# A change to a kernel

A Trainium2 kernel in raw Bass. Each change is traced through the code before it is run; then its result is given, and at the end why.

## The inputs

The reference program's inputs, by name, type and shape:

~~~text
r_dense_features: float32 [512, 128]
ids: int32 [512, 26]
tbl_0: float32 [125000, 128]
tbl_1: float32 [1250, 128]
tbl_2: float32 [1250, 128]
tbl_3: float32 [12500, 128]
tbl_4: float32 [1250, 128]
tbl_5: float32 [12500, 128]
tbl_6: float32 [12500, 128]
tbl_7: float32 [1000, 128]
tbl_8: float32 [1250, 128]
tbl_9: float32 [1250, 128]
tbl_10: float32 [12500, 128]
tbl_11: float32 [1250, 128]
tbl_12: float32 [12500, 128]
tbl_13: float32 [12500, 128]
tbl_14: float32 [1000, 128]
tbl_15: float32 [12500, 128]
tbl_16: float32 [1250, 128]
tbl_17: float32 [1000, 128]
tbl_18: float32 [1250, 128]
tbl_19: float32 [1000, 128]
tbl_20: float32 [1000, 128]
tbl_21: float32 [12500, 128]
tbl_22: float32 [1000, 128]
tbl_23: float32 [1000, 128]
tbl_24: float32 [1000, 128]
tbl_25: float32 [1000, 128]
W_top1: float32 [607, 512]
b_top1: float32 [512]
W_top2: float32 [512, 256]
b_top2: float32 [256]
W_top3: float32 [256, 1]
~~~

## The kernel

This version passes the check below.

~~~python
import concourse.bass as bass
from concourse import mybir
from contextlib import ExitStack
BATCH = 512
D = 128
P = 128
ROWS = [125000, 1250, 1250, 12500, 1250, 12500, 12500, 1000, 1250, 1250, 12500, 1250, 12500,
        12500, 1000, 12500, 1250, 1000, 1250, 1000, 1000, 12500, 1000, 1000, 1000, 1000]
NUM_SPARSE = len(ROWS)
F = NUM_SPARSE + 1
H1, H2 = 512, 256
NT = BATCH // P
ONE_HOT = [7, 14, 17, 19, 20, 22, 23, 24]
GATHERED = [i for i in range(NUM_SPARSE) if i not in ONE_HOT]
ORDER = [0] + [i + 1 for i in ONE_HOT + GATHERED]
G0 = 1 + len(ONE_HOT)
KR = 125
C = ROWS[ONE_HOT[0]] // KR
GROUPS = [GATHERED[i:i + 4] for i in range(0, len(GATHERED), 4)]
NG = len(GATHERED)
AFTER_QUARTER = [[[0, 1], [2], [3, 4], []], [[0], [1], [2], []]]
Q = 32
SLOTS = 6
FOLDED = F - 1 - P // Q * SLOTS
G1 = 1 + FOLDED
NQ = 4
QS = P // NQ
PAIR = 2 * P
PARTS = SLOTS + 1
TABLE_RING = 3
SPLIT_RING = 3
OH_RING = 6
EARLY = list(range(len(ONE_HOT) % TABLE_RING * C * D // H1, (len(ONE_HOT) % TABLE_RING + 1) * C * D // H1))
LATE = [c for c in range(SLOTS) if c not in EARLY]
W1_ORDER = [SLOTS] + EARLY + LATE
ACT_CHUNKS = [[C - 1] if k % 2 == 0 else [3, C - 1] for k in range(len(ONE_HOT))]
def made_by_act(k, c):
    return sum(map(len, ACT_CHUNKS[:k])) + len([i for i in ACT_CHUNKS[k] if i < c])
def made_by_dve(k, c):
    return C * k + c - made_by_act(k, c)
def pair_rows():
    row = D
    for a in range(F):
        for b in range(a + 1, F):
            f, g = sorted((ORDER.index(a), ORDER.index(b)))
            if g < G1:
                yield F + f, g - 1, row
            else:
                yield Q * ((g - G1) // SLOTS) + f, (g - G1) % SLOTS, row
            row += 1
def dlrm_tower(nc, dense_t, idx_dram, oh_ids, tables, w1_dram, wd_dram, b1_dram, w2_dram, b2_dram, w3_dram, out):
    fp32 = mybir.dt.float32
    f32r = mybir.dt.float32r
    i32 = mybir.dt.int32
    ALU = mybir.AluOpType
    ACT = mybir.ActivationFunctionType
    ctx = ExitStack()
    with ctx:
        def sb(name, shape, dt=fp32):
            return ctx.enter_context(nc.sbuf_tensor(name, shape, dt))
        def sem(name):
            return ctx.enter_context(nc.semaphore(name))
        idx = sb("idx", [P, NT, NUM_SPARSE], i32)
        rows = sb("rows", [P, 2, NG, D])
        space = sb("space", [P, PARTS * H1])
        table = space[:, 0:TABLE_RING * C * D].rearrange("p (r n) -> p r n", r=TABLE_RING)
        w1 = space[:, :].rearrange("p (c n) -> p c n", c=PARTS)
        table_hi = sb("table_hi", [P, SPLIT_RING, C * D], f32r)
        table_lo = sb("table_lo", [P, SPLIT_RING, C * D], f32r)
        ids_all = sb("ids_all", [P, TABLE_RING, BATCH], i32)
        square = sb("square", [P, BATCH])
        one = sb("one", [P, 1])
        one_hot = sb("one_hot", [P, OH_RING, BATCH], f32r)
        row_no_i = sb("row_no_i", [P, C], i32)
        row_no = sb("row_no", [P, C])
        minus_row_no = sb("minus_row_no", [P, C])
        ident = sb("ident", [P, P])
        e_t = sb("e_t", [D, BATCH, Q])
        dense = sb("dense", [D, BATCH])
        dense_hi = sb("dense_hi", [D, BATCH], f32r)
        dense_lo = sb("dense_lo", [D, BATCH], f32r)
        z = sb("z", [P, SLOTS, P])
        z_hi = sb("z_hi", [P, SLOTS, PAIR], f32r)
        z_lo = sb("z_lo", [P, SLOTS, PAIR], f32r)
        w1_hi = sb("w1_hi", [P, PARTS, H1], f32r)
        w1_lo = sb("w1_lo", [P, PARTS, H1], f32r)
        w2 = sb("w2", [P, H1 // P, H2])
        w3 = sb("w3", [P, H2 // P])
        b1 = sb("b1", [P, H1 // P])
        b2 = sb("b2", [P, H2 // P])
        h1 = sb("h1", [P, H1 // P, PAIR])
        h2 = square[:, :].rearrange("p (m b) -> p m b", m=H2 // P)
        y = sb("y", [1, BATCH])
        ps = ctx.enter_context(nc.psum_tensor("ps", [P, 8 * 512], fp32))
        bank = ps[:, :].rearrange("p (k n) -> p k n", k=8)
        gram = ps[:, :].rearrange("p (k t n) -> p k t n", k=4, n=P)
        l1_bank = [4, 5, 0, 1]
        idx_in = sem("idx_in")
        dense_in = sem("dense_in")
        ids_in = [sem(f"ids_in{i}") for i in range(TABLE_RING)]
        table_in = [[sem(f"table_in{i}_{h}") for h in range(2)] for i in range(TABLE_RING)]
        w_in = sem("w_in")
        wd_in = sem("wd_in")
        w1_early = sem("w1_early")
        w1_late = sem("w1_late")
        rows_in = [[sem(f"rows_in{t}_{q}") for q in range(len(GROUPS))] for t in range(NT)]
        cleared = sem("cleared")
        ident_ready = sem("ident_ready")
        iota_ready = sem("iota_ready")
        row_no_ready = sem("row_no_ready")
        pad_ready = sem("pad_ready")
        z_cleared = sem("z_cleared")
        copies_ready = sem("copies_ready")
        folded_act = sem("folded_act")
        folded_dve = sem("folded_dve")
        dense_ready = sem("dense_ready")
        dense_hi_ready = sem("dense_hi_ready")
        dense_lo_ready = sem("dense_lo_ready")
        w1_summed = sem("w1_summed")
        w1_hi_ready = sem("w1_hi_ready")
        w1_lo_ready = sem("w1_lo_ready")
        hi_ready = sem("hi_ready")
        lo_ready = sem("lo_ready")
        squared = sem("squared")
        one_hot_dve = sem("one_hot_dve")
        one_hot_act = sem("one_hot_act")
        one_hot_used = sem("one_hot_used")
        transposed = sem("transposed")
        table_kept = sem("table_kept")
        kept_act = sem("kept_act")
        kept_dve = sem("kept_dve")
        gram_done = sem("gram_done")
        z_act = sem("z_act")
        z_dve = sem("z_dve")
        z_hi_act = sem("z_hi_act")
        z_hi_dve = sem("z_hi_dve")
        z_lo_ready = sem("z_lo_ready")
        h1_done = sem("h1_done")
        h1_act = sem("h1_act")
        h1_dve = sem("h1_dve")
        h2_done = sem("h2_done")
        h2_act = sem("h2_act")
        h2_dve = sem("h2_dve")
        y_done = sem("y_done")
        y_kept = sem("y_kept")
        stored = sem("stored")
        def half_cols(h):
            return slice(h * C // 2 * D, (h + 1) * C // 2 * D)
        def wait_groups(eng, n):
            eng.wait_ge(kept_act, (n + 1) // 2)
            if n >= 2:
                eng.wait_ge(kept_dve, n // 2)
        def group_places(t, q):
            f = G0 + 4 * q
            return e_t[:, t * P:(t + 1) * P, f:f + len(GROUPS[q])].rearrange("p b f -> p f b")
        def group_bank(t, q):
            k = q if t == 0 else 6 + (t * len(GROUPS) + q) % 2
            return bank[:, k, 0:P * len(GROUPS[q])].rearrange("p (f b) -> p f b", b=P)
        def take_interactions(copy, eng, folded, t, q, quadrants):
            i = NQ * t + q
            two_banks = gram[:, i % (2 * NQ) % 3, :, :]
            def take(s, j, rows, g0, n):
                b0 = QS * q + s
                return copy(z[Q * j:Q * j + rows, 0:n, b0:b0 + QS - 3:4].rearrange("p c t -> p t c"),
                            two_banks[Q * s:Q * s + rows, :, F * s + g0:F * s + g0 + n])
            for s in quadrants:
                take(s, 0, Q, 1, FOLDED).then_inc(folded, 1)
            for s in quadrants:
                for j in range(1, 4):
                    take(s, j, Q, G1 + SLOTS * j, SLOTS)
            if i == 0:
                eng.wait_ge(z_cleared, 1)
            eng.wait_ge(folded, len(quadrants) * (i + 1))
            for s in quadrants:
                last = take(s, 0, F, G1, SLOTS)
            return last
        def z_quarter(array, t, q, s0, s1):
            b0 = QS * q + (0 if array is z else t % 2 * P)
            return array[:, :, b0:b0 + QS].rearrange("p c (g s) -> p c g s", s=4)[:, :, :, s0:s1]
        block = ctx.enter_context(nc.Block())
        @block.sync
        def _(sp):
            sp.dma_start(idx[:], idx_dram).then_inc(idx_in, 16)
            for k, f in enumerate(ONE_HOT):
                slot = k % TABLE_RING
                src = tables[f].rearrange("(p c) d -> p (c d)", p=KR)
                if k >= TABLE_RING:
                    sp.wait_ge(one_hot_dve, made_by_dve(k - TABLE_RING + 1, 0))
                    sp.wait_ge(one_hot_act, made_by_act(k - TABLE_RING + 1, 0))
                sp.dma_start(ids_all[:, slot, :], oh_ids[k:k + 1, :].partition_broadcast(P)).then_inc(ids_in[slot], 16)
                if k >= TABLE_RING:
                    sp.wait_ge(hi_ready, 2 * (k - TABLE_RING + 1))
                    sp.wait_ge(lo_ready, 2 * (k - TABLE_RING + 1))
                for h in range(2):
                    cols = half_cols(h)
                    sp.dma_start(table[0:112, slot, cols], src[0:112, cols]).then_inc(table_in[slot][h], 16)
                    sp.dma_start(table[112:KR, slot, cols], src[112:KR, cols]).then_inc(table_in[slot][h], 16)
                if k == 0:
                    sp.dma_start(dense[:], dense_t).then_inc(dense_in, 16)
            sp.dma_start(w2[:], w2_dram).then_inc(w_in, 16)
            sp.dma_start(w3[:], w3_dram).then_inc(w_in, 16)
            sp.dma_start(b1[:], b1_dram).then_inc(w_in, 16)
            sp.dma_start(b2[:], b2_dram).then_inc(w_in, 16)
            sp.dma_start(w1[:, SLOTS, :], wd_dram[0]).then_inc(wd_in, 16)
            sp.dma_start(h1[:, 0:2, :].rearrange("p n b -> p (n b)"), wd_dram[1]).then_inc(wd_in, 16)
            sp.wait_ge(hi_ready, 2 * (len(ONE_HOT) - 2))
            sp.wait_ge(lo_ready, 2 * (len(ONE_HOT) - 2))
            sp.dma_start(w1[:, EARLY[0]:EARLY[-1] + 1, :], w1_dram[:, EARLY[0]:EARLY[-1] + 1, :]).then_inc(w1_early, 16)
            sp.wait_ge(hi_ready, 2 * len(ONE_HOT))
            sp.wait_ge(lo_ready, 2 * len(ONE_HOT))
            sp.dma_start(w1[:, LATE[0]:LATE[-1] + 1, :], w1_dram[:, LATE[0]:LATE[-1] + 1, :]).then_inc(w1_late, 16)
            sp.wait_ge(y_kept, NT // 2)
            sp.dma_start(out, y[:]).then_inc(stored, 16)
            sp.wait_ge(stored, 16)
        @block.gpsimd
        def _(pool):
            nc.gpsimd.iota(row_no_i[:], pattern=[[1, C]], base=0, channel_multiplier=C).then_inc(iota_ready, 1)
            nc.gpsimd.memset(ident[:], 0.0).then_inc(cleared, 1)
            pool.wait_ge(cleared, 1)
            nc.gpsimd.affine_select(out=ident[:], in_=ident[:], compare_op=ALU.not_equal, fill=1.0, base=0,
                                    pattern=[[-1, P]], channel_multiplier=1).then_inc(ident_ready, 1)
            pool.wait_ge(idx_in, 16)
            for t in range(NT):
                for n, f in enumerate(GATHERED):
                    if t >= 2 and n % 4 == 0:
                        pool.wait_ge(transposed, (t - 2) * len(GROUPS) + n // 4 + 1)
                    nc.gpsimd.indirect_dma_start(
                        out=rows[:, t % 2, n, :], out_offset=None, in_=tables[f],
                        in_offset=bass.IndirectOffsetOnAxis(ap=idx[:, t, f:f + 1], axis=0),
                    ).then_inc(rows_in[t][n // 4], 16)
        @block.vector
        def _(dve):
            nc.vector.memset(e_t[:, :, F + FOLDED:Q], 0.0).then_inc(pad_ready, 1)
            nc.vector.memset(z[0:Q, FOLDED:SLOTS, :], 0.0).then_inc(z_cleared, 1)
            dve.wait_ge(iota_ready, 1)
            nc.vector.tensor_copy(row_no[:], row_no_i[:]).then_inc(row_no_ready, 1)
            nc.vector.tensor_scalar(minus_row_no[:], row_no_i[:], -1.0, None, ALU.mult).then_inc(row_no_ready, 1)
            nc.vector.memset(one[:], 1.0).then_inc(row_no_ready, 1)
            dve.wait_ge(row_no_ready, 3)
            def table_rest(k, h):
                cols = half_cols(h)
                dve.wait_ge(hi_ready, 2 * k + h + 1)
                if k >= SPLIT_RING:
                    dve.wait_ge(one_hot_used, C * (k - SPLIT_RING + 1))
                nc.vector.tensor_tensor(table_lo[0:KR, k % SPLIT_RING, cols], table[0:KR, k % TABLE_RING, cols],
                                        table_hi[0:KR, k % SPLIT_RING, cols].bitcast(fp32), ALU.subtract
                                        ).then_inc(lo_ready, 1)
            for k in range(len(ONE_HOT)):
                for c in range(C):
                    if k == 0 and c == 2:
                        table_rest(0, 0)
                    if c == 3:
                        table_rest(k, 1)
                    if c == C - 1 and k + 1 < len(ONE_HOT):
                        table_rest(k + 1, 0)
                    if c in ACT_CHUNKS[k]:
                        continue
                    if c == 0:
                        dve.wait_ge(ids_in[k % TABLE_RING], 16 * (k // TABLE_RING + 1))
                    n = C * k + c
                    if n >= OH_RING:
                        dve.wait_ge(one_hot_used, n - OH_RING + 1)
                    nc.vector.tensor_scalar(one_hot[0:KR, n % OH_RING, :], ids_all[0:KR, k % TABLE_RING, :],
                                            row_no[0:KR, c:c + 1], None, ALU.is_equal).then_inc(one_hot_dve, 1)
            def keep_groups(t, qs):
                for q in qs:
                    n = t * len(GROUPS) + q
                    if n % 2:
                        dve.wait_ge(transposed, n + 1)
                        nc.vector.tensor_copy(group_places(t, q), group_bank(t, q)).then_inc(kept_dve, 1)
            def z_rest(i):
                def quarter(array):
                    return z_quarter(array, i // NQ, i % NQ, 0, 4)
                dve.wait_ge(z_hi_dve, i + 1)
                dve.wait_ge(z_hi_act, i + 1)
                nc.vector.tensor_tensor(quarter(z_lo), quarter(z), quarter(z_hi).bitcast(fp32), ALU.subtract
                                        ).then_inc(z_lo_ready, 1)
            keep_groups(0, range(len(GROUPS)))
            dve.wait_ge(dense_hi_ready, 1)
            nc.vector.tensor_tensor(dense_lo[:], dense[:], dense_hi[:].bitcast(fp32), ALU.subtract
                                    ).then_inc(dense_lo_ready, 1)
            dve.wait_ge(wd_in, 32)
            nc.vector.tensor_tensor(w1[:, SLOTS, :], w1[:, SLOTS, :], h1[:, 0:2, :].rearrange("p n b -> p (n b)"),
                                    ALU.add).then_inc(w1_summed, 1)
            def weights_rest(i):
                c = W1_ORDER[i]
                dve.wait_ge(w1_hi_ready, i + 1)
                nc.vector.tensor_tensor(w1_lo[:, c, :], w1[:, c, :], w1_hi[:, c, :].bitcast(fp32),
                                        ALU.subtract).then_inc(w1_lo_ready, 1)
            for i in range(1 + len(EARLY)):
                weights_rest(i)
            for t in range(NT):
                for q in range(NQ):
                    i = NQ * t + q
                    dve.wait_ge(gram_done, i + 1)
                    if i >= NQ:
                        dve.wait_ge(z_lo_ready, i - NQ + 1)
                    take_interactions(nc.vector.tensor_copy, dve, folded_dve, t, q, (0, 1)).then_inc(z_dve, 1)
                    dve.wait_ge(z_dve, i + 1)
                    nc.vector.tensor_copy(z_quarter(z_hi, t, q, 0, 2), z_quarter(z, t, q, 0, 2)).then_inc(z_hi_dve, 1)
                    if t < NT - 1:
                        keep_groups(t + 1, AFTER_QUARTER[t % 2][q])
                    if q or t % 2:
                        z_rest(i - 1)
                    if q == NQ - 1 and t % 2:
                        z_rest(i)
                    if 1 <= i < PARTS - len(EARLY):
                        weights_rest(i + len(EARLY))
                if t % 2 == 0:
                    continue
                u = t // 2
                if u == 0:
                    dve.wait_ge(w_in, 16 * 4)
                for n in (1, 3):
                    dve.wait_ge(h1_done, 4 * u + n + 1)
                    nc.vector.tensor_scalar(h1[:, n, :], bank[:, l1_bank[n], 0:PAIR], b1[:, n:n + 1], 0.0,
                                            ALU.add, ALU.max).then_inc(h1_dve, 1)
                if t < NT - 1:
                    keep_groups(t + 1, range(3, len(GROUPS)))
                dve.wait_ge(h2_done, 2 * u + 2)
                nc.vector.tensor_scalar(h2[:, 1, :], bank[:, 3, 0:PAIR], b2[:, 1:2], 0.0, ALU.add, ALU.max
                                        ).then_inc(h2_dve, 1)
        @block.scalar
        def _(act):
            def keep_table(k):
                act.wait_ge(one_hot_used, C * (k + 1))
                nc.scalar.copy(e_t[:, :, 1 + k], bank[:, 6 + k % 2, :]).then_inc(table_kept, 1)
            def round_table(k, h):
                cols = half_cols(h)
                act.wait_ge(table_in[k % TABLE_RING][h], 32 * (k // TABLE_RING + 1))
                if k >= SPLIT_RING:
                    act.wait_ge(one_hot_used, C * (k - SPLIT_RING + 1))
                nc.scalar.copy(table_hi[0:KR, k % SPLIT_RING, cols], table[0:KR, k % TABLE_RING, cols]
                               ).then_inc(hi_ready, 1)
            def make_one_hot(k, c, half):
                made = made_by_act(k, c)
                if c == ACT_CHUNKS[k][0]:
                    act.wait_ge(ids_in[k % TABLE_RING], 16 * (k // TABLE_RING + 1))
                if made:
                    act.wait_ge(one_hot_act, made)
                nc.scalar.activation(square[0:KR, :], ids_all[0:KR, k % TABLE_RING, :], ACT.Square,
                                     bias=minus_row_no[0:KR, c:c + 1]).then_inc(squared, 1)
                if k + 1 < len(ONE_HOT):
                    for h in half:
                        round_table(k + 1, h)
                n = C * k + c
                if n >= OH_RING:
                    act.wait_ge(one_hot_used, n - OH_RING + 1)
                act.wait_ge(squared, made + 1)
                nc.scalar.activation(one_hot[0:KR, n % OH_RING, :], square[0:KR, :], ACT.Relu,
                                     bias=one[0:KR, :], scale=-2.0).then_inc(one_hot_act, 1)
            round_table(0, 0)
            round_table(0, 1)
            act.wait_ge(row_no_ready, 3)
            for k in range(len(ONE_HOT)):
                halves = [[0, 1]] if len(ACT_CHUNKS[k]) == 1 else [[0], [1]]
                for c, half in zip(ACT_CHUNKS[k], halves):
                    make_one_hot(k, c, half)
                if k >= 1:
                    keep_table(k - 1)
                if k == 2:
                    act.wait_ge(dense_in, 16)
                    nc.scalar.copy(e_t[:, :, 0], dense[:]).then_inc(dense_ready, 1)
                    nc.scalar.copy(e_t[:, :, F], dense[:]).then_inc(copies_ready, 1)
                if k == 4:
                    nc.scalar.copy(dense_hi[:], dense[:]).then_inc(dense_hi_ready, 1)
                    act.wait_ge(table_kept, 1)
                    nc.scalar.copy(e_t[:, :, F + 1], e_t[:, :, 1]).then_inc(copies_ready, 1)
            def keep_groups(t, qs):
                for q in qs:
                    n = t * len(GROUPS) + q
                    if n % 2 == 0:
                        act.wait_ge(transposed, n + 1)
                        nc.scalar.copy(group_places(t, q), group_bank(t, q)).then_inc(kept_act, 1)
            keep_groups(0, range(len(GROUPS)))
            keep_table(len(ONE_HOT) - 1)
            def round_weights(i):
                if i == 0:
                    act.wait_ge(w1_summed, 1)
                if i == 1:
                    act.wait_ge(w1_early, 16)
                if i == 1 + len(EARLY):
                    act.wait_ge(w1_late, 16)
                c = W1_ORDER[i]
                nc.scalar.copy(w1_hi[:, c, :], w1[:, c, :]).then_inc(w1_hi_ready, 1)
            for i in range(1 + len(EARLY)):
                round_weights(i)
            for t in range(NT):
                for q in range(NQ):
                    i = NQ * t + q
                    act.wait_ge(gram_done, i + 1)
                    if i >= NQ:
                        act.wait_ge(z_lo_ready, i - NQ + 1)
                    take_interactions(nc.scalar.copy, act, folded_act, t, q, (2, 3)).then_inc(z_act, 1)
                    act.wait_ge(z_act, i + 1)
                    nc.scalar.copy(z_quarter(z_hi, t, q, 2, 4), z_quarter(z, t, q, 2, 4)).then_inc(z_hi_act, 1)
                    if t < NT - 1:
                        keep_groups(t + 1, AFTER_QUARTER[t % 2][q])
                    if i + 1 + len(EARLY) < PARTS:
                        round_weights(i + 1 + len(EARLY))
                if t % 2 == 0:
                    continue
                u = t // 2
                if u == 0:
                    act.wait_ge(w_in, 16 * 4)
                for n in (0, 2):
                    act.wait_ge(h1_done, 4 * u + n + 1)
                    nc.scalar.activation(h1[:, n, :], bank[:, l1_bank[n], 0:PAIR], ACT.Relu, bias=b1[:, n:n + 1]
                                         ).then_inc(h1_act, 1)
                if t < NT - 1:
                    keep_groups(t + 1, range(3, len(GROUPS)))
                act.wait_ge(h2_done, 2 * u + 1)
                nc.scalar.activation(h2[:, 0, :], bank[:, 2, 0:PAIR], ACT.Relu, bias=b2[:, 0:1]).then_inc(h2_act, 1)
                act.wait_ge(y_done, u + 1)
                nc.scalar.copy(y[:, u * PAIR:(u + 1) * PAIR], bank[0:1, 2, PAIR:2 * PAIR]).then_inc(y_kept, 1)
        @block.tensor
        def _(pe):
            def transpose_groups(t, qs):
                for q in qs:
                    n = t * len(GROUPS) + q
                    pe.wait_ge(rows_in[t][q], 16 * len(GROUPS[q]))
                    if n >= len(GROUPS) + 2:
                        wait_groups(pe, n - 1)
                    for i in range(len(GROUPS[q])):
                        last = nc.tensor.transpose(group_bank(t, q)[:, i, :], rows[:, t % 2, 4 * q + i, :], ident[:])
                    last.then_inc(transposed, 1)
            pe.wait_ge(ident_ready, 1)
            n = 0
            for k in range(len(ONE_HOT)):
                q = k - len(ONE_HOT) + len(GROUPS)
                if q >= 0:
                    transpose_groups(0, [q])
                if k >= 2:
                    pe.wait_ge(table_kept, k - 1)
                for c in range(C):
                    if c in (0, C // 2):
                        pe.wait_ge(hi_ready, 2 * k + int(c > 0) + 1)
                        pe.wait_ge(lo_ready, 2 * k + int(c > 0) + 1)
                    if c in ACT_CHUNKS[k]:
                        pe.wait_ge(one_hot_act, made_by_act(k, c) + 1)
                    else:
                        pe.wait_ge(one_hot_dve, made_by_dve(k, c) + 1)
                    rows_c = slice(c * D, (c + 1) * D)
                    nc.tensor.matmul(bank[:, 6 + k % 2, :], table_hi[0:KR, k % SPLIT_RING, rows_c],
                                     one_hot[0:KR, n % OH_RING, :], start=c == 0, stop=False)
                    nc.tensor.matmul(bank[:, 6 + k % 2, :], table_lo[0:KR, k % SPLIT_RING, rows_c],
                                     one_hot[0:KR, n % OH_RING, :], start=False, stop=c == C - 1
                                     ).then_inc(one_hot_used, 1)
                    n += 1
            for t in range(NT):
                u = t // 2
                wait_groups(pe, (t + 1) * len(GROUPS))
                if t == 0:
                    pe.wait_ge(pad_ready, 1)
                    pe.wait_ge(dense_ready, 1)
                    pe.wait_ge(copies_ready, FOLDED)
                    pe.wait_ge(table_kept, len(ONE_HOT))
                for q in range(NQ):
                    i = t % 2 * NQ + q
                    if i >= 3:
                        pe.wait_ge(z_act, NQ * t + q - 2)
                        pe.wait_ge(z_dve, NQ * t + q - 2)
                    elif i == 1 and u:
                        pe.wait_ge(y_kept, u)
                    for g in range(QS // 4):
                        b0 = t * P + q * QS + 4 * g
                        last = nc.tensor.matmul(gram[:, i % 3, g, 0:4 * F],
                                                e_t[:, b0:b0 + 4, :].rearrange("p s f -> p (s f)"),
                                                e_t[:, b0:b0 + 4, 0:F], start=True, stop=True)
                    last.then_inc(gram_done, 1)
                    if t < NT - 1:
                        transpose_groups(t + 1, AFTER_QUARTER[t % 2][q])
                if t % 2 == 0:
                    continue
                cols = slice(u * PAIR, (u + 1) * PAIR)
                def layer1(n, weights, part, x, start=False, stop=False):
                    return nc.tensor.matmul(bank[:, l1_bank[n], 0:PAIR], weights[:, part, n * P:(n + 1) * P], x,
                                            start=start, stop=stop)
                if u == 0:
                    pe.wait_ge(dense_lo_ready, 1)
                    pe.wait_ge(w1_hi_ready, 1)
                    pe.wait_ge(w1_lo_ready, 1)
                for n in range(H1 // P):
                    if n % 2 == 0:
                        pe.wait_ge(z_act, NQ * t + 2 + n // 2)
                        pe.wait_ge(z_dve, NQ * t + 2 + n // 2)
                    layer1(n, w1_hi, SLOTS, dense_hi[:, cols], start=True)
                    layer1(n, w1_hi, SLOTS, dense_lo[:, cols])
                    layer1(n, w1_lo, SLOTS, dense_hi[:, cols])
                if u == 0:
                    pe.wait_ge(w1_hi_ready, PARTS)
                    pe.wait_ge(w1_lo_ready, PARTS)
                pe.wait_ge(z_hi_act, NQ * (t + 1))
                pe.wait_ge(z_hi_dve, NQ * (t + 1))
                for n in range(H1 // P):
                    for c in range(SLOTS):
                        layer1(n, w1_hi, c, z_hi[:, c, :])
                        layer1(n, w1_lo, c, z_hi[:, c, :])
                    if n == 0:
                        pe.wait_ge(z_lo_ready, NQ * (t + 1))
                    for c in range(SLOTS):
                        last = layer1(n, w1_hi, c, z_lo[:, c, :], stop=c == SLOTS - 1)
                    last.then_inc(h1_done, 1)
                if t < NT - 1:
                    transpose_groups(t + 1, range(3, len(GROUPS)))
                for m in range(H2 // P):
                    for n in range(H1 // P):
                        if m == 0:
                            if n % 2 == 0:
                                pe.wait_ge(h1_act, 2 * u + n // 2 + 1)
                            else:
                                pe.wait_ge(h1_dve, 2 * u + n // 2 + 1)
                        last = nc.tensor.matmul(bank[:, 2 + m, 0:PAIR], w2[:, n, m * P:(m + 1) * P], h1[:, n, :],
                                                start=n == 0, stop=n == H1 // P - 1)
                    last.then_inc(h2_done, 1)
                y_row = bank[0:1, 2, PAIR:2 * PAIR]
                pe.wait_ge(h2_act, u + 1)
                nc.tensor.matmul(y_row, w3[:, 0:1], h2[:, 0, :], start=True, stop=False)
                pe.wait_ge(h2_dve, u + 1)
                nc.tensor.matmul(y_row, w3[:, 1:2], h2[:, 1, :], start=False, stop=True).then_inc(y_done, 1)
def kernel(**inputs):
    import numpy as np
    import concourse.bacc as bacc
    from concourse.bass_utils import run_bass_kernel_spmd
    ids = np.asarray(inputs["ids"])
    w1 = np.asarray(inputs["W_top1"])
    pairs = D + F * (F - 1) // 2
    w1_laid = np.zeros((P, SLOTS, H1), w1.dtype)
    for p, c, row in pair_rows():
        w1_laid[p, c] = w1[row]
    laid_out = {
        "dense_t": np.asarray(inputs["r_dense_features"]).T,
        "idx": ids.reshape(NT, P, NUM_SPARSE).transpose(1, 0, 2),
        "oh_ids": ids.T[ONE_HOT],
        "w1": w1_laid,
        "wd": np.stack([w1[0:D], w1[pairs:pairs + D]]),
        "b1": np.asarray(inputs["b_top1"]).reshape(H1 // P, P).T,
        "w2": np.asarray(inputs["W_top2"]).reshape(H1 // P, P, H2).transpose(1, 0, 2),
        "b2": np.asarray(inputs["b_top2"]).reshape(H2 // P, P).T,
        "w3": np.asarray(inputs["W_top3"]).reshape(H2 // P, P).T,
    }
    laid_out.update({f"tbl_{i}": inputs[f"tbl_{i}"] for i in range(NUM_SPARSE)})
    nc = bacc.Bacc("TRN2", target_bir_lowering=False, num_devices=1)
    arrays, dram = {}, {}
    for name, a in laid_out.items():
        a = np.ascontiguousarray(a)
        arrays[f"in_{name}"] = a
        dram[name] = nc.dram_tensor(f"in_{name}", a.shape, mybir.dt.from_np(a.dtype), kind="ExternalInput").ap()
    out = nc.dram_tensor("out_y", (1, BATCH), mybir.dt.float32, kind="ExternalOutput").ap()
    dlrm_tower(nc, dram["dense_t"], dram["idx"], dram["oh_ids"], [dram[f"tbl_{i}"] for i in range(NUM_SPARSE)],
               dram["w1"], dram["wd"], dram["b1"], dram["w2"], dram["b2"], dram["w3"], out)
    result = run_bass_kernel_spmd(nc, [arrays], core_ids=[0])
    return result.results[0]["out_y"].reshape(BATCH, 1)
~~~

## The check

Each version is built for the chip and then run in the instruction-level simulator with its race detector on. The run must end, and the outputs must be finite and agree with the reference within bounds. A version can fail by a data race, a semaphore race, a deadlock, NaN or inf, wrong values, a read of memory that it has not written, or a refusal by the build. The simulator fills memory that was never written with NaN and refuses most reads of bytes that still belong to an earlier tile.

## Change 1, to the kernel above

~~~diff
--- before.py
+++ after.py
@@ -89,6 +89,10 @@
         b1 = sb("b1", [P, H1 // P])
         b2 = sb("b2", [P, H2 // P])
         h1 = sb("h1", [P, H1 // P, PAIR])
+        w2_hi = table_hi[:, 0, :].rearrange("p (n m) -> p n m", n=H1 // P)
+        w2_lo = table_lo[:, 0, :].rearrange("p (n m) -> p n m", n=H1 // P)
+        h1_hi = table_hi[:, 1, :].rearrange("p (n b) -> p n b", n=H1 // P)
+        h1_lo = table_lo[:, 1, :].rearrange("p (n b) -> p n b", n=H1 // P)
         h2 = square[:, :].rearrange("p (m b) -> p m b", m=H2 // P)
         y = sb("y", [1, BATCH])
         ps = ctx.enter_context(nc.psum_tensor("ps", [P, 8 * 512], fp32))
@@ -136,8 +140,11 @@
         z_hi_dve = sem("z_hi_dve")
         z_lo_ready = sem("z_lo_ready")
         h1_done = sem("h1_done")
-        h1_act = sem("h1_act")
-        h1_dve = sem("h1_dve")
+        h1_ready = sem("h1_ready")
+        h1_hi_ready = sem("h1_hi_ready")
+        h1_lo_ready = sem("h1_lo_ready")
+        w2_hi_ready = sem("w2_hi_ready")
+        w2_lo_ready = sem("w2_lo_ready")
         h2_done = sem("h2_done")
         h2_act = sem("h2_act")
         h2_dve = sem("h2_dve")
@@ -311,10 +318,17 @@
                 u = t // 2
                 if u == 0:
                     dve.wait_ge(w_in, 16 * 4)
-                for n in (1, 3):
+                    dve.wait_ge(w2_hi_ready, 1)
+                    nc.vector.tensor_tensor(w2_lo[:], w2[:], w2_hi[:].bitcast(fp32), ALU.subtract
+                                            ).then_inc(w2_lo_ready, 1)
+                for n in range(H1 // P):
                     dve.wait_ge(h1_done, 4 * u + n + 1)
                     nc.vector.tensor_scalar(h1[:, n, :], bank[:, l1_bank[n], 0:PAIR], b1[:, n:n + 1], 0.0,
-                                            ALU.add, ALU.max).then_inc(h1_dve, 1)
+                                            ALU.add, ALU.max).then_inc(h1_ready, 1)
+                    dve.wait_ge(h1_ready, 4 * u + n + 1)
+                    dve.wait_ge(h1_hi_ready, 4 * u + n + 1)
+                    nc.vector.tensor_tensor(h1_lo[:, n, :], h1[:, n, :], h1_hi[:, n, :].bitcast(fp32), ALU.subtract
+                                            ).then_inc(h1_lo_ready, 1)
                 if t < NT - 1:
                     keep_groups(t + 1, range(3, len(GROUPS)))
                 dve.wait_ge(h2_done, 2 * u + 2)
@@ -403,10 +417,11 @@
                 u = t // 2
                 if u == 0:
                     act.wait_ge(w_in, 16 * 4)
-                for n in (0, 2):
+                    nc.scalar.copy(w2_hi[:], w2[:]).then_inc(w2_hi_ready, 1)
+                for n in range(H1 // P):
                     act.wait_ge(h1_done, 4 * u + n + 1)
-                    nc.scalar.activation(h1[:, n, :], bank[:, l1_bank[n], 0:PAIR], ACT.Relu, bias=b1[:, n:n + 1]
-                                         ).then_inc(h1_act, 1)
+                    nc.scalar.activation(h1_hi[:, n, :], bank[:, l1_bank[n], 0:PAIR], ACT.Relu, bias=b1[:, n:n + 1]
+                                         ).then_inc(h1_hi_ready, 1)
                 if t < NT - 1:
                     keep_groups(t + 1, range(3, len(GROUPS)))
                 act.wait_ge(h2_done, 2 * u + 1)
@@ -503,16 +518,21 @@
                     last.then_inc(h1_done, 1)
                 if t < NT - 1:
                     transpose_groups(t + 1, range(3, len(GROUPS)))
-                for m in range(H2 // P):
-                    for n in range(H1 // P):
-                        if m == 0:
-                            if n % 2 == 0:
-                                pe.wait_ge(h1_act, 2 * u + n // 2 + 1)
-                            else:
-                                pe.wait_ge(h1_dve, 2 * u + n // 2 + 1)
-                        last = nc.tensor.matmul(bank[:, 2 + m, 0:PAIR], w2[:, n, m * P:(m + 1) * P], h1[:, n, :],
-                                                start=n == 0, stop=n == H1 // P - 1)
-                    last.then_inc(h2_done, 1)
+                if u == 0:
+                    pe.wait_ge(w2_hi_ready, 1)
+                    pe.wait_ge(w2_lo_ready, 1)
+                for n in range(H1 // P):
+                    pe.wait_ge(h1_hi_ready, 4 * u + n + 1)
+                    pe.wait_ge(h1_lo_ready, 4 * u + n + 1)
+                    for m in range(H2 // P):
+                        h2_sum = bank[:, 2 + m, 0:PAIR]
+                        m_cols = slice(m * P, (m + 1) * P)
+                        nc.tensor.matmul(h2_sum, w2_hi[:, n, m_cols], h1_hi[:, n, :], start=n == 0, stop=False)
+                        nc.tensor.matmul(h2_sum, w2_lo[:, n, m_cols], h1_hi[:, n, :], start=False, stop=False)
+                        last = nc.tensor.matmul(h2_sum, w2_hi[:, n, m_cols], h1_lo[:, n, :], start=False,
+                                                stop=n == H1 // P - 1)
+                        if n == H1 // P - 1:
+                            last.then_inc(h2_done, 1)
                 y_row = bank[0:1, 2, PAIR:2 * PAIR]
                 pe.wait_ge(h2_act, u + 1)
                 nc.tensor.matmul(y_row, w3[:, 0:1], h2[:, 0, :], start=True, stop=False)
~~~

### Trace

1. The diff, hunk by hunk.
 - Views: `w2_hi`/`w2_lo` over slot 0 of `table_hi`/`table_lo`, and `h1_hi`/`h1_lo` over slot 1.
 - Semaphores: `h1_act` and `h1_dve` go. `h1_ready`, `h1_hi_ready`, `h1_lo_ready`, `w2_hi_ready` and `w2_lo_ready` come.
 - Vector: makes `w2_lo` once, then for n = 0..3 reads `bank[:, l1_bank[n], 0:PAIR]` into `h1` and subtracts `h1_hi` into `h1_lo`.
 - Scalar: makes `w2_hi` once, then for n = 0..3 reads `bank[:, l1_bank[n], 0:PAIR]` into `h1_hi`.
 - Tensor: layer 2 becomes n outer and m inner, three f32r products each, in banks 2 and 3.

2. Shapes. C = 1000/125 = 8, so a slot holds C*D = 1024 elements. `w2_hi` needs 4*256 = 1024 and `h1_hi` needs 4*PAIR = 4*256 = 1024. Both fit exactly and no SBUF is added. The stationary slice is [128, 128] and the moving one [128, 256]. Both are f32r, and the output is 256 fp32 columns, half a bank. The subtractions have SBUF inputs from partition 0 on, and the `bitcast(fp32)` form matches `table_rest`. These operands are legal.

3. Are table slots 0 and 1 still being read when overwritten? Tables k = 0, 3, 6 use slot 0 and k = 1, 4, 7 use slot 1. The scalar queue ran `keep_table(7)`, with `act.wait_ge(one_hot_used, C * (k + 1))` = 64, the last table matmul. The tensor engine had waited for `lo_ready` 16 before that, so the vector subtractions that read `table_hi` are also finished. The vector queue has waited for `gram_done` 8, issued after all one-hot matmuls, and matmuls complete in program order. The reuse is ordered.

4. Are all partitions of the new views written? The tables fill only `0:KR` = 125 partitions, but `w2_hi[:]`, `w2_lo[:]`, `h1_hi[:, n, :]` and `h1_lo[:, n, :]` write all 128. The tensor engine waits for `w2_hi_ready` 1, `w2_lo_ready` 1, and `h1_hi_ready`, `h1_lo_ready` at 4u+n+1 before its reads. For u = 0, n = 0 that is 1; for u = 1, n = 3 it is 8. There is no unwritten read.

5. Weight arrival. Both engines wait `w_in` 64 before touching `w2`. Four DMAs add 16 each, so 64 is the full total and no partial sum can meet it. The vector queue then waits `w2_hi_ready` 1 before reading `w2_hi`.

6. `h1` also held `wd_dram[1]`. Its reader is the vector addition that increments `w1_summed`. The scalar queue waits for that and raises `w1_hi_ready`, which the vector queue waits for in `weights_rest(0)`. The vector writes to `h1[:, 0, :]` come long after. Inside the new loop, `dve.wait_ge(h1_ready, 4 * u + n + 1)` orders the same-engine read after the write, which the pipeline flush alone would not.

7. Reuse at u = 1. The scalar queue waits `h2_done` 1 and then `y_done` 1. The y matmul follows every layer-2 matmul, so `h1_hi` is free. Its vector reader finished before `h1_lo_ready` 4, which the tensor engine waited for. The vector queue waits `h2_done` 2, raised by the m = 1, n = 3 last product, so `h1_lo` is free too. `h1` is read only by the subtraction behind that same chain.

8. Layer-2 accumulation. The m groups are now open together: m = 0 in bank 2, m = 1 in bank 3. Starts occur only at n = 0, on the first product of each. A start clears bits in its own bank only, so neither group harms the other. `h2_done` rises once for m = 0 and then once for m = 1, giving 2u+1 and 2u+2 as before. Gram data of i = 7 in banks 2 and 3 was copied before `z_hi_act` and `z_hi_dve` reached 8.

9. The removed waits `h1_act` and `h1_dve` also protected banks 0, 1, 4, 5 from the next gram writes. At t = 2, q = 0 the tensor engine writes banks 0 and 1. It has by then waited `h1_hi_ready` 4 (scalar reads done) and `h1_lo_ready` 4. The latter follows `h1_ready` 4, so the vector reads are done. That protection survives.

10. Can the queues lock? Scalar: `w_in`, `w2_hi`, then `h1_done` 1..4, with nothing awaited from the vector queue in that loop. Vector: `w2_hi_ready`, then `h1_done` and `h1_hi_ready`. Tensor: layer 1 raises `h1_done` 1..4. Its transposes n = 13 and 14 need the first 12 and the first 13 groups (`wait_groups(pe, n - 1)` counts 12 and 13, groups indexed to 12), all kept by the end of the quarters. Then it waits on both h1 streams. There is no cycle.

11. What orders the two engines at the layer-1 banks? For n = 0, u = 0 the vector queue does `dve.wait_ge(h1_done, 4 * u + n + 1)` and reads bank 4, columns 0:256, all 128 partitions. The scalar queue does `act.wait_ge(h1_done, 4 * u + n + 1)` and reads the same bytes. The vector wait for `h1_hi_ready` stands after its bank read, so it does not separate them. For n = 1 (bank 5) the value is 2 on both queues, for n = 3 (bank 1) it is 4, and at u = 1, n = 3 it is 8.

12. Could chance timing separate them? At n = 0 `w2_lo` can delay the vector queue, but layer 1 runs long enough for that to end first. At n = 1 both queues have drained n = 0 and sit on `h1_done` 2, released by one increment. Overlap is likely, and nothing forbids it.

13. Does a read against a read count? The Trainium skill, on the PSUM page, states that two engines on one bank and 32-partition quadrant collide, reads against reads included, with an error and mostly wrong data. The earlier code kept clear of this: n in (0, 2) went to scalar and (1, 3) to vector, in different banks. The gram copies use quadrants (2, 3) and (0, 1). The new loops break that separation in all four quadrants of banks 4, 5, 0 and 1.

14. Ranking. SBUF reuse, counts, groups and shapes all close. The remaining fault is the unordered scalar and vector access to each layer-1 bank, which should be met first at the end of t = 1. The values themselves would be right if the simulator permitted parallel reads; that is the main doubt. The forecast is a reported PSUM bank conflict.

Verdict before the run: it fails with a data race (chance of passing: 36 in 100).

### Result

The version failed with a data race.

~~~text
PsumBankConflict: PSUM bank conflict (core 0): Activation READ(ps) and the earlier DVE READ(ps) both use PSUM bank 4, partitions 0-31, and nothing orders them: the earlier instruction is DVE instruction #186 and engine Activation is only synchronized with DVE instructions through #184.
Prior Instruction I-696 : DVE TensorScalarPtr wait:S[h1_done]>=1 out=[dt.float32@h1_set:[[1024, 128], [1, 256]]] in=[dt.float32@ps_set+2048:[[4096, 128], [1, 256]], dt.float32@b1_set:[[4, 128], [1, 1]], 0] op0=AluOpType.add reverse0=False op1=AluOpType.max reverse1=False apply_transpose=False is_tensor_scalar_addr=False is_scalar_tensor_tensor=False is_tensor_tensor_scan=False negate_second_output=False  update:S[h1_ready]++1
Current Instruction I-1169 : ACT Activation wait:S[h1_done]>=1 out=[dt.float32r@table_hi_set+1024:[[3072, 128], [1, 256]]] in=[dt.float32@ps_set+2048:[[4096, 128], [1, 256]], dt.float32@b1_set:[[4, 128], [1, 1]], 1, 0] func=ActivationFunctionType.Relu  update:S[h1_hi_ready]++1
~~~

## Trying a fix

Step 11 found this fault: DVE I-696 and Activation I-1169 both wait only for `h1_done` 1 and read bank 4. Activation's progress covers DVE through #184, not #186. The `h1_hi_ready` wait must precede the vector bank read, covering every `n` and both pairs.

~~~diff
--- before.py
+++ after.py
@@ -324,8 +324,8 @@
                 for n in range(H1 // P):
                     dve.wait_ge(h1_done, 4 * u + n + 1)
+                    dve.wait_ge(h1_hi_ready, 4 * u + n + 1)
                     nc.vector.tensor_scalar(h1[:, n, :], bank[:, l1_bank[n], 0:PAIR], b1[:, n:n + 1], 0.0,
                                             ALU.add, ALU.max).then_inc(h1_ready, 1)
                     dve.wait_ge(h1_ready, 4 * u + n + 1)
-                    dve.wait_ge(h1_hi_ready, 4 * u + n + 1)
                     nc.vector.tensor_tensor(h1_lo[:, n, :], h1[:, n, :], h1_hi[:, n, :].bitcast(fp32), ALU.subtract
                                             ).then_inc(h1_lo_ready, 1)
~~~

The scalar read of each layer-1 bank now completes before the vector read starts, while the scalar queue moves on to another bank. The counts stay 4u+n+1, and the scalar loop awaits nothing from the vector queue, so no cycle arises. The subtraction still follows both waits. The remaining risk is a later fault in the reused table slots or in layer 2 that the bank conflict hid; the traced waits appear to cover both. Chance of passing: 90 in 100.

The patched version passed the check.

The run confirms that the moved wait removes the conflict and that no later fault shows in the simulator; the patched version was not run on a chip. The patch cures the fault. It gives up the overlap of the two reads of one sum, while Scalar may still read the next bank beside Vector. The whole of the change is kept, and the printed code shows no other place to mend.

## Why change 1 failed

The rule that decides the case is in the Trainium skill's PSUM page: two engines that access one bank and quadrant at the same time collide, reads against reads included. The page measured an error and mostly wrong data on trn2, so a chip would be harmed where the reads overlap; this kernel on a chip is not run. Before the change, n in (0, 2) went to Scalar and (1, 3) to Vector, so no layer-1 sum had two readers.

The trace in hindsight. The forecast before the first run was right. Step 11 decided it, and step 13 supplied the rule.

Step 7 says "`h1` is read only by the subtraction"; the `w1_summed` addition also reads `h1[:, 0:2, :]`, as step 6 itself says, so the word holds only from the first layer-1 sum written to `h1` on. Its conclusion stands.

Step 12 rests on guessed timing and was not needed: the missing order is reported at n = 0 already. The result settles step 14's doubt, since the checker does count two reads. The pass of the patched version supports the closures in steps 3 to 10 in the simulator only.

To carry over. When a change makes two engines access the same PSUM bank and quadrant, reading or writing, at the same columns or not, check that a wait on the completion of one access orders it before the other; a wait placed after the second access does not order the bank.
